# A change to a kernel

A Trainium2 kernel in Tile. Each change is traced through the code before it is run; then its result is given, and at the end why.

## The inputs

From the reference program:

~~~python
kernel_name = 'mk_adj_seq_d1_adj_256_870abe'
def setup_inputs(seed: int = 0):
    np.random.seed(seed)
    _w = jnp.asarray
    def _rec_inputs():
        import jax
        import jax.numpy as jnp
        _gk = jax.random.key(seed)
        x = -9.806e-05 + 1 * jax.random.normal(jax.random.fold_in(_gk, 1), (16, 1024, 256), jnp.float32)
        _a = jax.random.bernoulli(jax.random.fold_in(_gk, 2), 0.00390625, (1024, 1024))
        _a = jnp.logical_or(_a, jnp.swapaxes(_a, -1, -2))
        _a = jnp.logical_or(_a, jnp.eye(1024, dtype=bool))
        _af = _a.astype(jnp.float32)
        _af = _af * jax.random.uniform(jax.random.fold_in(_gk, 3), (1024, 1024), jnp.float32, 0.05, 0.189921)
        adj = _af
        return x, adj
    x, adj = _rec_inputs()
    def _L0_gnn_setup():
        import jax, jax.numpy as jnp
        import numpy as np
        B, C, D = (16, 128, 256)
        key = jax.random.key(seed)
        ks = jax.random.split(key, 12)
        s = 0.05
        return {'h_t': jax.random.normal(ks[0], (B, C, D), jnp.float32), 'A_a': jax.random.normal(ks[1], (C, C), jnp.float32) * s, 'A_m': jax.random.normal(ks[2], (C, C), jnp.float32) * s, 'W1': jax.random.normal(ks[3], (2 * D, D), jnp.float32) * s, 'b1': jax.random.normal(ks[4], (D,), jnp.float32) * s, 'W2': jax.random.normal(ks[5], (D, 1), jnp.float32) * s, 'b2': jax.random.normal(ks[6], (1,), jnp.float32) * s, 'Wa': jax.random.normal(ks[7], (D, D), jnp.float32) * s, 'ba': jax.random.normal(ks[8], (D,), jnp.float32) * s, 'Wm': jax.random.normal(ks[9], (D, D), jnp.float32) * s, 'bm': jax.random.normal(ks[10], (D,), jnp.float32) * s, 'beta1': jnp.float32(1.0), 'beta2': jnp.float32(1.0), 'beta3': jnp.float32(1.0)}
    _L0_gnn_all = _L0_gnn_setup()
    _L0_gnn_in = {k: v for k, v in _L0_gnn_all.items() if k in ('W1', 'b1', 'W2', 'b2', 'Wa', 'ba', 'Wm', 'bm', 'beta1', 'beta2', 'beta3', )}
    del _L0_gnn_all
    return {
        "x": x,
        "adj": adj,
        "L0_gnn_W1": _L0_gnn_in["W1"],
        "L0_gnn_b1": _L0_gnn_in["b1"],
        "L0_gnn_W2": _L0_gnn_in["W2"],
        "L0_gnn_b2": _L0_gnn_in["b2"],
        "L0_gnn_Wa": _L0_gnn_in["Wa"],
        "L0_gnn_ba": _L0_gnn_in["ba"],
        "L0_gnn_Wm": _L0_gnn_in["Wm"],
        "L0_gnn_bm": _L0_gnn_in["bm"],
        "L0_gnn_beta1": _L0_gnn_in["beta1"],
        "L0_gnn_beta2": _L0_gnn_in["beta2"],
        "L0_gnn_beta3": _L0_gnn_in["beta3"],
    }
~~~

## The kernel

This version passes the check below.

~~~python
from contextlib import ExitStack
import concourse.bass as bass
import concourse.tile as tile
from concourse import bass_isa, mybir
from concourse._compat import with_exitstack
FP = mybir.dt.float32
FR = mybir.dt.float32r
I32 = mybir.dt.int32
AF = mybir.ActivationFunctionType
ALU = mybir.AluOpType
AX = mybir.AxisListType
P = 128
@with_exitstack
def kernel_body(
    ctx: ExitStack,
    tc: tile.TileContext,
    x: bass.AP,
    xT: bass.AP,
    adj: bass.AP,
    adjT: bass.AP,
    W1: bass.AP,
    b1: bass.AP,
    W2: bass.AP,
    b2: bass.AP,
    Wa: bass.AP,
    ba: bass.AP,
    Wm: bass.AP,
    bm: bass.AP,
    beta1: bass.AP,
    beta2: bass.AP,
    beta3: bass.AP,
    out: bass.AP,
):
    nc = tc.nc
    B, N, D = x.shape
    NT = N // P
    DC = D // P
    GB = 4
    NG = B // GB
    GD = GB * D
    W = 64
    NW = P // W
    TW = 5
    E = TW * P
    S = 24
    V = 32
    LO = [0, 6, 20, 32, 32]
    RC = 5 + S
    BIG = float(N * N)
    assert D == 256 and DC == 2 and NW == 2 and S % 8 == 0
    const = ctx.enter_context(tc.tile_pool(name="const", bufs=1))
    dram = ctx.enter_context(tc.tile_pool(name="dram", bufs=1, space=bass.MemoryType.DRAM))
    table = [dram.tile([N, 2 * GD], FP, name=f"table{g}") for g in range(NG)]
    adj_flat = adjT.rearrange("v (u one) -> (v u) one", one=1)
    x_rows = x.rearrange("b n d -> n b d")
    xT_rows = xT.rearrange("b (c p) n -> p (b c) n", p=P)
    def load_rows(src, n, name):
        t = const.tile([P, n], FP, name=name)
        nc.scalar.dma_start(t, bass.AP(tensor=src.tensor, offset=src.offset, ap=[[0, P], [1, n]]))
        return t
    def load_weights(src, name):
        t = const.tile([P, DC, D], FP, name=name)
        nc.scalar.dma_start(t, src.rearrange("(c p) k -> p c k", p=P))
        return t
    w_u = load_weights(W1[0:D], "w_u")
    w_v = load_weights(W1[D:2 * D], "w_v")
    b1_b = load_rows(b1, D, "b1_b")
    w2_b = load_rows(W2, D, "w2_b")
    b2_b = load_rows(b2, 1, "b2_b")
    def fixed(shape, name, dt=FP):
        return const.tile(shape, dt, name=name)
    ones = fixed([P, 2], "ones")
    nc.vector.memset(ones[:, 0:1], 1.0)
    nc.vector.memset(ones[:, 1:2], -1.0)
    ukey = fixed([P, N], "ukey")
    nc.vector.tensor_tensor_scan(ukey, ones[:, 0:1].to_broadcast([P, N]), ones[:, 1:2].to_broadcast([P, N]),
                                 float(N + 1), ALU.mult, ALU.add)
    upto = fixed([P, E], "upto")
    nc.vector.tensor_scalar(upto, ukey[:, :E], -1.0, float(N), ALU.mult, ALU.add)
    rows32 = fixed([P, 32], "rows32")
    nc.vector.transpose(rows32, upto[:, :32])
    row = rows32[:, 0:1]
    for q in range(1, P // 32):
        sl = slice(32 * q, 32 * q + 32)
        nc.vector.tensor_scalar(row[sl], row[sl], float(32 * q), None, ALU.add)
    late = fixed([P, 1], "late")
    nc.vector.tensor_scalar(late, row, float(W), None, ALU.is_ge)
    soon = fixed([P, 1], "soon")
    nc.vector.tensor_scalar(soon, row, float(W), None, ALU.is_lt)
    inw = fixed([P, 1], "inw")
    nc.vector.scalar_tensor_tensor(inw, late, -float(W), row, ALU.mult, ALU.add)
    since = fixed([P, 1], "since")
    until = fixed([P, 1], "until")
    hit = fixed([P, 1], "hit")
    nc.vector.memset(since, 0.0)
    nc.vector.memset(until, float(P))
    for lo in LO[1:]:
        nc.vector.tensor_scalar(hit, inw, float(lo), float(P), ALU.is_ge, ALU.mult)
        nc.vector.tensor_tensor(until, until, hit, ALU.add)
    for lo in LO[:-1]:
        nc.vector.tensor_scalar(hit, inw, float(lo + V), float(P), ALU.is_ge, ALU.mult)
        nc.vector.tensor_tensor(since, since, hit, ALU.add)
    ahead = fixed([P, P], "ahead")
    nc.vector.tensor_scalar(ahead[:, :W], upto[:, :W], row, None, ALU.is_gt)
    nc.vector.tensor_scalar(ahead[:, W:], upto[:, W:P], row, late, ALU.is_gt, ALU.mult)
    slot_of = fixed([P, NW, TW], "slot_of")
    for w in range(NW):
        nc.vector.tensor_scalar(slot_of[:, w, :], upto[:, :TW], float(P), row, ALU.mult, ALU.add)
    swap = fixed([P, P], "swap", FR)
    for w in range(NW):
        nc.vector.tensor_scalar(swap[:, w * W:(w + 1) * W], upto[:, (1 - w) * W:(2 - w) * W], row, None, ALU.is_equal)
    ident = fixed([P, P], "ident")
    nc.vector.tensor_scalar(ident, upto[:, :P], row, None, ALU.is_equal)
    place = fixed([P, NW, TW, V], "place")
    for w in range(NW):
        for j in range(TW):
            nc.vector.tensor_scalar(place[:, w, j, :], upto[:, :V], float(LO[j]), None, ALU.add)
    slot, nth = upto, upto[:, :S]
    unit = fixed([P, P], "unit", FR)
    nc.vector.tensor_scalar(unit, upto[:, :P], 0.0, None, ALU.is_ge)
    edge = fixed([P, 1], "edge")
    nc.vector.tensor_scalar(edge, inw, 0.0, None, ALU.is_equal)
    def spread(parts, v):
        nc.vector.tensor_copy(parts, v)
        nc.vector.tensor_tensor(parts[W:], v[W:], parts[W:].bitcast(FP), ALU.subtract)
        nc.vector.tensor_scalar(parts, parts.bitcast(FP), edge, None, ALU.mult)
    b1_p = fixed([P, D], "b1_p", FR)
    spread(b1_p, b1_b)
    bias_p = fixed([P, D], "bias_p", FR)
    uidx = const.tile([P, NT * NW, TW], I32, name="uidx")
    vidx = const.tile([P, NT * NW, TW], I32, name="vidx")
    val = const.tile([P, NT * NW, TW], FP, name="val")
    onehot = const.tile([P, NT * NW, TW, V], mybir.dt.bfloat16, name="onehot")
    whose = const.tile([P, NT * NW, E], mybir.dt.uint8, name="whose")
    thr = const.tile([P, NT], FP, name="thr")
    rest = const.tile([P, NT], FP, name="rest")
    nc.gpsimd.memset(val, 0.0)
    turns = const.tile([P, NT + 1], I32, name="turns")
    main = ctx.enter_context(ExitStack())
    gat = main.enter_context(tc.tile_pool(name="gat", bufs=1))
    one = main.enter_context(tc.tile_pool(name="one", bufs=1))
    big = main.enter_context(tc.tile_pool(name="big", bufs=2))
    hts = main.enter_context(tc.tile_pool(name="hts", bufs=NT + 2))
    wk = main.enter_context(tc.tile_pool(name="wk", bufs=3))
    psc = main.enter_context(tc.tile_pool(name="psc", bufs=2, space=bass.MemoryType.PSUM))
    psa = main.enter_context(tc.tile_pool(name="psa", bufs=1, space=bass.MemoryType.PSUM))
    psm = main.enter_context(tc.tile_pool(name="psm", bufs=2, space=bass.MemoryType.PSUM))
    def small(name):
        return psm.tile([P, 512], FP, name="misc")
    def aside(vt):
        return psc.tile([P, GD], FP, name="pc") if vt < EARLY else small("pl")
    def lists(vt):
        key = big.tile([P, N], FP, name="key", bufs=2)
        nc.sync.dma_start(key, adjT[vt * P:(vt + 1) * P, :])
        yield
        R = wk.tile([P, RC], FP, name="R", bufs=2)
        top = R[:, 5:5 + S]
        count = wk.tile([P, 1], FP, name="count", bufs=2)
        unread = one.tile([P, N], mybir.dt.uint8, name="unread")
        nc.vector.scalar_tensor_tensor(key, key, 0.0, ukey, ALU.not_equal, ALU.mult)
        nc.scalar.activation(unread, key, AF.Sign, accum_out=count)
        for s in range(0, S, 8):
            yield
            nc.vector.max(top[:, s:s + 8], key)
            if s + 8 < S:
                nc.vector.scalar_tensor_tensor(key, key, top[:, s + 7:s + 8], key, ALU.is_lt, ALU.mult)
        used = wk.tile([P, S], FP, name="used", bufs=2)
        nc.vector.tensor_scalar(used, top, 0.0, None, ALU.is_gt, ALU.add, accum_out=R[:, 0:1])
        nc.vector.tensor_scalar(R[:, 2:3], row, float(N), float(vt * P * N), ALU.mult, ALU.add)
        nc.vector.memset(R[:, 3:4], 1.0)
        nc.vector.tensor_copy(R[:, 4:5], inw)
        yield
        pw = aside(vt)
        nc.tensor.matmul(pw[:, 0:1], ahead, R[:, 0:1], start=True, stop=True)
        yield
        first = R[:, 1:2]
        nc.vector.tensor_copy(first, pw[:, 0:1])
        held = wk.tile([P, 1], FP, name="held", bufs=2)
        nc.vector.tensor_scalar(held, first, -1.0, until, ALU.mult, ALU.add)
        nc.vector.tensor_scalar(held, held, 0.0, R[:, 0:1], ALU.max, ALU.min)
        nc.vector.scalar_tensor_tensor(held, first, since, held, ALU.is_ge, ALU.mult)
        nc.vector.tensor_tensor(R[:, 0:1], held, first, ALU.add)
        nc.vector.tensor_tensor(rest[:, vt:vt + 1], count, held, ALU.subtract)
        mark = big.tile([P, E], FP, name="made")
        nc.vector.tensor_scalar(mark, slot, R[:, 0:1], None, ALU.is_lt)
        none = wk.tile([P, 1], FP, name="none", bufs=2)
        nc.vector.tensor_scalar(none, held, 0.0, float(N + 1), ALU.is_equal, ALU.mult)
        nc.vector.tensor_scalar(held, held, -1.0, None, ALU.add)
        nc.vector.scalar_tensor_tensor(mark, slot, first, mark, ALU.is_ge, ALU.mult)
        last = wk.tile([P, 1], FP, name="last", bufs=2)
        nc.vector.scalar_tensor_tensor(used, nth, held, top, ALU.is_equal, ALU.mult, accum_out=last)
        nc.vector.tensor_tensor(thr[:, vt:vt + 1], last, none, ALU.add)
        yield
        RR = wk.tile([P, NW, RC], FP, name="RR", bufs=2)
        few = wk.tile([P, E], mybir.dt.uint8, name="few", bufs=2)
        nc.scalar.copy(few, mark)
        for w, mine in enumerate((soon, late)):
            nc.vector.tensor_scalar(RR[:, w, :], R, mine, None, ALU.mult)
            for h in range(2):
                nc.sync.dma_start(whose[h * W:(h + 1) * W, vt * NW + w, :], few[w * W:(w + 1) * W])
        pe = aside(vt)
        for j in range(TW):
            nc.tensor.matmul(pe[:, j * NW * RC:(j + 1) * NW * RC], mark[:, j * P:(j + 1) * P],
                             RR.rearrange("p w r -> p (w r)"), start=True, stop=True)
        yield
        M = NW * TW
        L = wk.tile([P, M, RC], FP, name="L", bufs=2)
        nc.scalar.copy(L.rearrange("p (w j) r -> p w j r", w=NW),
                       pe[:, :M * RC].rearrange("p (j w r) -> p w j r", w=NW, r=RC))
        yield
        s_of = wk.tile([P, M], FP, name="s_of", bufs=2)
        nc.vector.tensor_tensor(s_of, slot_of.rearrange("p w j -> p (w j)"), L[:, :, 1], ALU.subtract)
        eq = wk.tile([P, M, S], FP, name="eq", bufs=1)
        nc.vector.tensor_tensor(eq, nth.unsqueeze(1).to_broadcast([P, M, S]),
                                s_of.unsqueeze(2).to_broadcast([P, M, S]), ALU.is_equal)
        nc.vector.tensor_tensor(eq, eq, L[:, :, 5:], ALU.mult)
        k_of = wk.tile([P, M], FP, name="k_of", bufs=2)
        nc.vector.tensor_reduce(k_of, eq, AX.X, ALU.add)
        sl = slice(vt * NW, (vt + 1) * NW)
        nc.vector.tensor_scalar(uidx[:, sl].rearrange("p w j -> p (w j)"), k_of, -1.0, float(N), ALU.mult, ALU.add)
        nc.vector.tensor_tensor(k_of, L[:, :, 2], k_of, ALU.subtract)
        nc.vector.scalar_tensor_tensor(k_of, L[:, :, 3], -BIG, k_of, ALU.mult, ALU.add)
        nc.vector.tensor_scalar(vidx[:, sl].rearrange("p w j -> p (w j)"), k_of, BIG + N, None, ALU.add)
        nc.vector.tensor_tensor(onehot[:, sl].rearrange("p w j v -> p (w j) v"),
                                place.rearrange("p w j v -> p (w j) v"),
                                L[:, :, 4:5].to_broadcast([P, M, V]), ALU.is_equal)
        wanted.extend((i, j) for i in range(vt * NW, (vt + 1) * NW) for j in range(TW))
    wanted = []
    def fetch_val(n):
        for i, j in wanted[:n]:
            nc.gpsimd.indirect_dma_start(
                out=val[:, i, j:j + 1], out_offset=None, in_=adj_flat,
                in_offset=bass.IndirectOffsetOnAxis(ap=vidx[:, i, j:j + 1], axis=0),
                bounds_check=N * N - 1, oob_is_err=False)
        del wanted[:n]
    longest = const.tile([P, NT], FP, name="longest")
    def count_rest():
        most = const.tile([P, 1], FP, name="most")
        nc.vector.tensor_reduce(most, longest, AX.X, ALU.max)
        nc.vector.tensor_copy(turns[:, :NT], longest)
        nc.vector.tensor_copy(turns[:, NT:], most)
    due = {}
    def after(step, f):
        due.setdefault(step, []).append(f)
    hTs = {}
    def load_hT(k):
        g, nt = divmod(k, NT)
        hTs[k] = hts.tile([P, GB, DC, P], FP, name="hT")
        nc.sync.dma_start(hTs[k].rearrange("p b c n -> p (b c) n"),
                          xT_rows[:, g * GB * DC:(g + 1) * GB * DC, nt * P:(nt + 1) * P])
    def copy_h(k):
        g, nt = divmod(k, NT)
        nc.scalar.dma_start(table[g][nt * P:(nt + 1) * P, GD:].rearrange("n (b d) -> n b d", b=GB),
                            x_rows[nt * P:(nt + 1) * P, g * GB:(g + 1) * GB, :])
    def half_product(p, hT, wt, h, begun):
        for bb in range(2):
            for i in range(DC):
                nc.tensor.matmul(p[:, bb * D:(bb + 1) * D], hT[:, 2 * h + bb, i, :], wt[:, i, :],
                                 start=(i == 0 and not begun), stop=(i == DC - 1), skip_group_check=begun)
    def add_row(p, parts):
        nc.tensor.matmul(p, unit, parts.unsqueeze(1).to_broadcast([P, 2, D]),
                         start=True, stop=False, skip_group_check=True)
    def rows(k):
        g, nt = divmod(k, NT)
        tab = big.tile([P, GD], FP, name="tab")
        for h in range(2):
            step = yield
            c = slice(2 * h * D, (2 * h + 2) * D)
            p = small("p")
            half_product(p, hTs[k], w_u, h, False)
            nc.scalar.copy(tab[:, c], p)
        after(step + 1, lambda: nc.sync.dma_start(table[g][nt * P:(nt + 1) * P, :GD], tab))
    cuts = {}
    def halves(k):
        X = cuts[k] = big.tile([P, NW, GD], FR, name="X")
        low = one.tile([P, GD], FR, name="low")
        for h in range(2):
            step = yield
            c = slice(2 * h * D, (2 * h + 2) * D)
            p = small("p")
            add_row(p, b1_p)
            half_product(p, hTs[k], w_v, h, True)
            nc.scalar.copy(X[:, 0, c], p)
            after(step + 1, lambda c=c, p=p: nc.vector.tensor_tensor(
                low[:, c], p, X[:, 0, c].bitcast(FP), ALU.subtract))
        yield
        nc.scalar.copy(X[W:, 1, :], X[W:, 0, :].bitcast(FP))
        for h in range(2):
            yield
            c = slice(2 * h * D, (2 * h + 2) * D)
            pl = small("pl")
            nc.tensor.matmul(pl, swap, low[:, c], start=True, stop=True)
            for w in range(NW):
                s = slice((1 - w) * W, (2 - w) * W)
                nc.scalar.copy(X[s, w, c], pl[s])
    NF = 5
    fetched = []
    for i in range(NF):
        t = gat.tile([P, 2 * GD], FP, name=f"fetched{i}")
        nc.gpsimd.memset(t, 0.0)
        fetched.append(t)
    def chain(*gens):
        for gen in gens:
            yield from gen
    EARLY = 3
    engines = mybir.EngineType
    main.enter_context(tc.manual_schedule(
        engines={engines.PE, engines.DVE, engines.Activation, engines.Pool, engines.SP}))
    def do(step):
        for f in due.pop(step, ()):
            f()
    def go(gen, step):
        try:
            gen.send(step)
        except StopIteration:
            pass
    pair = [lists(0), lists(1)]
    next(pair[0])
    load_hT(0)
    next(pair[1])
    load_hT(1)
    made, at = 2, 0
    OP = 2 * NT
    piece = parts = None
    for m in range(OP):
        step = m - OP - 10
        k, h = divmod(m, 2)
        if h == 0:
            if k + 2 < NT:
                load_hT(k + 2)
            copy_h(k)
            piece = rows(k)
            next(piece)
        go(piece, step)
        if m in (4, 5, 6, 10, 11):
            if m == 4:
                parts = halves(0)
                next(parts)
            go(parts, step)
        for _ in range((m + 1) * 10 * EARLY // OP - m * 10 * EARLY // OP):
            i = at % 2 if pair[at % 2] else (at + 1) % 2
            at += 1
            if pair[i] and next(pair[i], 0) == 0:
                pair[i] = lists(made) if made < EARLY else None
                made += 1
                if pair[i]:
                    next(pair[i])
                if made == 3:
                    fetch_val(2)
        do(step)
        if m == OP - 6:
            w_a = load_weights(Wa, "w_a")
            w_m = load_weights(Wm, "w_m")
            bias = load_rows(bm, D, "bias")
            ba_b = load_rows(ba, D, "ba_b")
            be1 = load_rows(beta1, 1, "be1")
            be2 = load_rows(beta2, 1, "be2")
            be3 = load_rows(beta3, 1, "be3")
    for i in range(2):
        for _ in pair[i] or ():
            pass
    do(-10)
    load_hT(NT)
    copy_h(NT)
    def scale_late():
        nc.vector.tensor_scalar(ba_b, ba_b, be2, None, ALU.mult)
        nc.vector.scalar_tensor_tensor(bias, bias, be3, ba_b, ALU.mult, ALU.add)
        spread(bias_p, bias)
        nc.vector.tensor_scalar(w_a, w_a, be2, None, ALU.mult)
        nc.vector.tensor_scalar(w_m, w_m, be3, None, ALU.mult)
    after(3, scale_late)
    T = TW * NW
    BS = NG * NT
    def where(n):
        k, s = divmod(n, T)
        g, vt = divmod(k, NT)
        w, j = divmod(s, TW)
        return k, g, vt, w, j
    marks, pcs, accs, hbs, LTs, lefts = {}, {}, {}, {}, {}, {}
    def fetch(n):
        k, g, vt, w, j = where(n)
        nc.gpsimd.indirect_dma_start(
            out=fetched[n % NF], out_offset=None, in_=table[g],
            in_offset=bass.IndirectOffsetOnAxis(ap=uidx[:, vt * NW + w, j:j + 1], axis=0),
            bounds_check=N - 1, oob_is_err=False)
    def load_mark(q):
        marks[q] = big.tile([P, E], FR, name="mark")
        nc.scalar.copy(marks[q], whose[:, q % (NT * NW), :])
    def expand(n):
        k, g, vt, w, j = where(n)
        pcs[n] = psc.tile([P, GD], FP, name="pc")
        for h in range(2):
            c = slice(2 * h * D, (2 * h + 2) * D)
            nc.tensor.matmul(pcs[n][:, c], marks[n // TW][:, j * P:(j + 1) * P], cuts[k][:, w, c],
                             start=True, stop=True)
    def left_adj(n):
        k, g, vt, w, j = where(n)
        i = vt * NW + w
        lefts[n] = wk.tile([P, 1 + GB, V], FP, name="left")
        nc.scalar.activation(lefts[n][:, 0, :], onehot[:, i, j, :], AF.Copy, scale=val[:, i, j:j + 1])
    def gate(n):
        k, g, vt, w, j = where(n)
        t = big.tile([P, GB, D], FP, name="t")
        nc.vector.tensor_tensor(t, fetched[n % NF][:, :GD].rearrange("p (b d) -> p b d", b=GB),
                                pcs.pop(n).rearrange("p (b d) -> p b d", b=GB), ALU.add)
        sc = wk.tile([P, GB], FP, name="sc")
        for b in range(GB):
            nc.vector.scalar_tensor_tensor(t[:, b, :], t[:, b, :], 0.0, w2_b,
                                           ALU.max, ALU.mult, accum_out=sc[:, b:b + 1])
        gt = wk.tile([P, GB], FP, name="gt")
        nc.scalar.activation(gt, sc, AF.Sigmoid, bias=b2_b)
        for b in range(GB):
            nc.scalar.activation(lefts[n][:, 1 + b, :], lefts[n][:, 0, :], AF.Copy, scale=gt[:, b:b + 1])
    def aggregate(n):
        k, g, vt, w, j = where(n)
        if j == 0:
            accs[n // TW] = psa.tile([P, GB, DC, 2, W], FP, name="acc")
        left, f, acc = lefts.pop(n), fetched[n % NF], accs[n // TW]
        for b in range(GB):
            for c in range(DC):
                d = GD + b * D + c * P
                nc.tensor.matmul(acc[:, b, c, :, LO[j]:LO[j] + V], f[:, d:d + P], left[:, 0:b + 2:b + 1, :],
                                 start=(j == 0 and b % 2 == 0 and c == 0), stop=(j == TW - 1),
                                 skip_group_check=True)
    def window_end(q, step):
        k, w = divmod(q, NW)
        acc = accs.pop(q)
        if w == 0:
            LTs[k] = big.tile([P, GB * DC, 2, P], FP, name="LT")
        LT = LTs[k]
        v = slice(w * W, (w + 1) * W)
        for h in range(2):
            i = slice(h * GB * DC // 2, (h + 1) * GB * DC // 2)
            nc.scalar.copy(LT[:, i, :, v], acc[:, h * GB // 2:(h + 1) * GB // 2].rearrange("p b c k v -> p (b c) k v"))
        def times_h():
            nc.vector.tensor_tensor(LT[:, :, 0, v], LT[:, :, 0, v],
                                    hTs[k].rearrange("p b c n -> p (b c) n")[:, :, v], ALU.mult)
            if w == NW - 1:
                del hTs[k]
        after(step + 1, times_h)
    def block_end(k):
        g, vt = divmod(k, NT)
        hb = hbs[k]
        for h in range(2):
            for bb in range(2):
                step = yield
                if bb == 0:
                    pz = small("pz")
                    add_row(pz, bias_p)
                b = 2 * h + bb
                for i, wt in enumerate((w_m, w_a)):
                    for c in range(DC):
                        nc.tensor.matmul(pz[:, bb * D:(bb + 1) * D], LTs[k][:, b * DC + c, i, :], wt[:, c, :],
                                         start=False, stop=(i == 1 and c == DC - 1), skip_group_check=True)
            def add(h=h, pz=pz):
                nc.vector.scalar_tensor_tensor(hb[:, 2 * h:2 * h + 2, :], hb[:, 2 * h:2 * h + 2, :], be1,
                                               pz.rearrange("p (b d) -> p b d", b=2), ALU.mult, ALU.add)
            after(step + 1, add)
        after(step + 2, lambda: nc.sync.dma_start(
            out[g * GB:(g + 1) * GB, vt * P:(vt + 1) * P, :].rearrange("b p d -> p b d"), hb))
        del hbs[k], LTs[k]
    more = chain(*[lists(vt) for vt in range(EARLY, NT)])
    end = parts = piece = None
    load_mark(0)
    for n in range(2):
        expand(n)
    left_adj(0)
    for n in range(NF):
        fetch(n)
        fetch_val(2)
    total = BS * T
    for n in range(total + T):
        k, s = divmod(n, T)
        g, vt = divmod(k, NT)
        if s == 0 and k < BS:
            hbs[k] = big.tile([P, GB, D], FP, name="h_blk")
            nc.sync.dma_start(hbs[k], x_rows[vt * P:(vt + 1) * P, g * GB:(g + 1) * GB, :])
        if 1 <= n <= total:
            aggregate(n - 1)
            fetch_val(2)
            if n - 1 + NF < total:
                fetch(n - 1 + NF)
            if n % TW == 0:
                window_end(n // TW - 1, n)
        if n < total:
            gate(n)
            if n + 1 < total:
                left_adj(n + 1)
        if n % TW == 1 and n // TW + 1 < total // TW:
            load_mark(n // TW + 1)
        do(n)
        if 0 < n < total:
            next(more, None)
        if s in (2, 3, 4, 5) and 0 < k <= BS:
            if s == 2:
                end = block_end(k - 1)
                next(end)
            go(end, n)
        if k + 1 < BS and s in (0, 1, 3, 6, 7):
            if s == 0:
                parts = halves(k + 1)
                next(parts)
            go(parts, n)
        if s == 2 and k + NT + 1 < NG * NT:
            load_hT(k + NT + 1)
            copy_h(k + NT + 1)
        if n in (2, 3) or s in (8, 9) and k + NT + 1 < NG * NT:
            if s in (2, 8):
                piece = rows(NT if s == 2 else k + NT + 1)
                next(piece)
            go(piece, n)
        if n + 2 < total:
            expand(n + 2)
        if n == 60:
            nc.gpsimd.partition_all_reduce(longest, rest, P, bass_isa.ReduceOp.max)
            after(n + 12, count_rest)
    assert not due and next(more, None) is None
    main.close()
    any_left = nc.values_load(turns[0:1, NT:NT + 1], min_val=0, max_val=N,
                              skip_runtime_bounds_check_because="a count of at most N")
    with tc.If(any_left > 0):
        with ExitStack() as s2:
            fb = s2.enter_context(tc.tile_pool(name="fb", bufs=1))
            fw = s2.enter_context(tc.tile_pool(name="fw", bufs=2))
            fps = s2.enter_context(tc.tile_pool(name="fps", bufs=1, space=bass.MemoryType.PSUM))
            for vt in range(NT):
                hb = fb.tile([P, B, D], FP, name="fb_h")
                nc.sync.dma_start(hb, x_rows[vt * P:(vt + 1) * P, :, :])
                pvb = fb.tile([P, B, D], FP, name="fb_pv")
                for b in range(B):
                    hT = fw.tile([P, DC, P], FP, name="fb_hT")
                    nc.sync.dma_start(hT, xT_rows[:, b * DC:(b + 1) * DC, vt * P:(vt + 1) * P])
                    pp = fps.tile([P, D], FP, name="fb_pp")
                    for c in range(DC):
                        nc.tensor.matmul(pp, hT[:, c, :], w_v[:, c, :], start=(c == 0), stop=(c == DC - 1))
                    nc.vector.tensor_tensor(pvb[:, b, :], pp, b1_b, ALU.add)
                adj_b = fb.tile([P, N], FP, name="fb_adj")
                nc.sync.dma_start(adj_b, adjT[vt * P:(vt + 1) * P, :])
                key = fb.tile([P, N], FP, name="fb_key")
                nc.vector.scalar_tensor_tensor(key, adj_b, 0.0, ukey, ALU.not_equal, ALU.mult)
                nc.vector.scalar_tensor_tensor(key, key, thr[:, vt:vt + 1], key, ALU.is_lt, ALU.mult)
                am = fb.tile([P, 2, B, D], FP, name="fb_am")
                nc.vector.memset(am, 0.0)
                f = fb.tile([P, 2 * GD], FP, name="fb_f")
                nc.vector.memset(f, 0.0)
                n_turns = nc.values_load(turns[0:1, vt:vt + 1], min_val=0, max_val=N,
                                         skip_runtime_bounds_check_because="a count of at most N")
                with tc.For_i(0, n_turns, 1):
                    top = fw.tile([P, 8], FP, name="fb_top")
                    nc.vector.max(top, key)
                    idx = fw.tile([P, 1], I32, name="fb_idx")
                    nc.vector.tensor_scalar(idx, top[:, 0:1], -1.0, float(N), ALU.mult, ALU.add)
                    v1 = fw.tile([P, 1], FP, name="fb_val")
                    pick = fw.tile([P, N], FP, name="fb_pick", bufs=1)
                    nc.vector.scalar_tensor_tensor(pick, ukey, top[:, 0:1], adj_b, ALU.is_equal, ALU.mult,
                                                   accum_out=v1)
                    nc.vector.scalar_tensor_tensor(key, key, top[:, 0:1], key, ALU.is_lt, ALU.mult)
                    for g in range(NG):
                        nc.gpsimd.indirect_dma_start(
                            out=f, out_offset=None, in_=table[g],
                            in_offset=bass.IndirectOffsetOnAxis(ap=idx, axis=0),
                            bounds_check=N - 1, oob_is_err=False)
                        sc = fw.tile([P, GB], FP, name="fb_sc")
                        for b in range(GB):
                            hid = fw.tile([P, D], FP, name="fb_hid")
                            nc.vector.tensor_tensor(hid, f[:, b * D:(b + 1) * D], pvb[:, g * GB + b, :], ALU.add)
                            nc.vector.scalar_tensor_tensor(hid, hid, 0.0, w2_b, ALU.max, ALU.mult,
                                                           accum_out=sc[:, b:b + 1])
                        wt = fw.tile([P, GB], FP, name="fb_wt")
                        nc.scalar.activation(wt, sc, AF.Sigmoid, bias=b2_b)
                        nc.vector.tensor_scalar(wt, wt, v1, None, ALU.mult)
                        for b in range(GB):
                            hu = f[:, GD + b * D:GD + (b + 1) * D]
                            gb = g * GB + b
                            nc.vector.scalar_tensor_tensor(am[:, 0, gb, :], hu, v1, am[:, 0, gb, :],
                                                           ALU.mult, ALU.add)
                            nc.vector.scalar_tensor_tensor(am[:, 1, gb, :], hu, wt[:, b:b + 1], am[:, 1, gb, :],
                                                           ALU.mult, ALU.add)
                nc.vector.tensor_tensor(am[:, 0], am[:, 0], hb, ALU.mult)
                ob = out[:, vt * P:(vt + 1) * P, :].rearrange("b p d -> p b d")
                nc.sync.dma_start(hb, ob)
                for b in range(B):
                    pt = fps.tile([P, 2, DC, P], FP, name="fb_pt")
                    lt = fw.tile([P, 2, DC, P], FP, name="fb_lt")
                    for k in range(2):
                        for c in range(DC):
                            nc.tensor.transpose(pt[:, k, c, :], am[:, k, b, c * P:(c + 1) * P], ident)
                    nc.vector.tensor_copy(lt, pt)
                    pz = fps.tile([P, D], FP, name="fb_pz")
                    for k, w in enumerate((w_m, w_a)):
                        for c in range(DC):
                            nc.tensor.matmul(pz, lt[:, k, c, :], w[:, c, :],
                                             start=(k == 0 and c == 0), stop=(k == 1 and c == DC - 1))
                    nc.vector.tensor_tensor(hb[:, b, :], pz, hb[:, b, :], ALU.add)
                nc.sync.dma_start(ob, hb)
_W = ["W1", "b1", "W2", "b2", "Wa", "ba", "Wm", "bm", "beta1", "beta2", "beta3"]
_OUTS = [((16, 1024, 256), "float32")]
def kernel(**inputs):
    import numpy as _np
    import concourse.bacc as _bacc
    import concourse.tile as _tile
    from concourse import mybir as _mybir
    from concourse.bass_utils import run_bass_kernel_spmd as _run
    nc = _bacc.Bacc("TRN2", target_bir_lowering=False, num_devices=1)
    x, adj = _np.asarray(inputs["x"]), _np.asarray(inputs["adj"])
    laid = {"x": x, "xT": x.transpose(0, 2, 1), "adj": adj, "adjT": adj.T}
    for name in _W:
        a = _np.asarray(inputs["L0_gnn_" + name])
        laid[name] = a if name in ("W1", "Wa", "Wm") else a.reshape(-1)
    arrays, args = {}, []
    for name, a in laid.items():
        a = _np.ascontiguousarray(a)
        arrays[f"in_{name}_dram"] = a
        args.append(nc.dram_tensor(f"in_{name}_dram", a.shape, _mybir.dt.from_np(a.dtype), kind="ExternalInput").ap())
    for i, (shape, dtype) in enumerate(_OUTS):
        dt = _mybir.dt.from_np(_np.dtype(dtype))
        args.append(nc.dram_tensor(f"out_{i}_dram", shape, dt, kind="ExternalOutput").ap())
    with _tile.TileContext(nc) as tc:
        kernel_body(tc, *args)
    r = _run(nc, [arrays], core_ids=[0])
    return r.results[0]["out_0_dram"]
~~~

## The check

Each version is built for the chip and then run in the instruction-level simulator with its race detector on. The run must end, and the outputs must be finite and agree with the reference within bounds. A version can fail by a data race, a semaphore race, a deadlock, NaN or inf, wrong values, a read of memory that it has not written, or a refusal by the build. The simulator fills memory that was never written with NaN and refuses most reads of bytes that still belong to an earlier tile. Tile gives a tile its slot at its first write; tiles of one tag take their slots in the order in which the code first writes them, while other ready work may be reordered; a deadlock over slots is found when the kernel is built.

## Change 1, to the kernel above

~~~diff
--- before.py
+++ after.py
@@ -44,7 +44,8 @@
     E = TW * P
     S = 24
     V = 32
-    LO = [0, 6, 20, 32, 32]
+    HALVES = [[0], [0], [0, 1], [1], [1]]
+    OFF = [0, V, 2 * V, 4 * V, 5 * V, 6 * V]
     RC = 5 + S
     BIG = float(N * N)
     assert D == 256 and DC == 2 and NW == 2 and S % 8 == 0
@@ -53,7 +54,7 @@
     table = [dram.tile([N, 2 * GD], FP, name=f"table{g}") for g in range(NG)]
     adj_flat = adjT.rearrange("v (u one) -> (v u) one", one=1)
     x_rows = x.rearrange("b n d -> n b d")
-    xT_rows = xT.rearrange("b (c p) n -> p (b c) n", p=P)
+    xT_rows = xT.rearrange("b (c p) n -> p b c n", p=P)
     def load_rows(src, n, name):
         t = const.tile([P, n], FP, name=name)
         nc.scalar.dma_start(t, bass.AP(tensor=src.tensor, offset=src.offset, ap=[[0, P], [1, n]]))
@@ -89,20 +90,29 @@
     nc.vector.tensor_scalar(soon, row, float(W), None, ALU.is_lt)
     inw = fixed([P, 1], "inw")
     nc.vector.scalar_tensor_tensor(inw, late, -float(W), row, ALU.mult, ALU.add)
+    upper = fixed([P, 1], "upper")
+    nc.vector.tensor_scalar(upper, inw, float(V), None, ALU.is_ge)
+    lower = fixed([P, 1], "lower")
+    nc.vector.tensor_scalar(lower, inw, float(V), None, ALU.is_lt)
+    MID = TW // 2
+    until = fixed([P, 1], "until")
+    nc.vector.tensor_scalar(until, upper, float((TW - 1 - MID) * P), float((MID + 1) * P), ALU.mult, ALU.add)
     since = fixed([P, 1], "since")
-    until = fixed([P, 1], "until")
-    hit = fixed([P, 1], "hit")
-    nc.vector.memset(since, 0.0)
-    nc.vector.memset(until, float(P))
-    for lo in LO[1:]:
-        nc.vector.tensor_scalar(hit, inw, float(lo), float(P), ALU.is_ge, ALU.mult)
-        nc.vector.tensor_tensor(until, until, hit, ALU.add)
-    for lo in LO[:-1]:
-        nc.vector.tensor_scalar(hit, inw, float(lo + V), float(P), ALU.is_ge, ALU.mult)
-        nc.vector.tensor_tensor(since, since, hit, ALU.add)
+    nc.vector.tensor_scalar(since, upper, float(MID * P), None, ALU.mult)
+    base = fixed([P, 1], "base")
+    nc.vector.tensor_scalar(base, upper, float(E), None, ALU.mult)
     ahead = fixed([P, P], "ahead")
-    nc.vector.tensor_scalar(ahead[:, :W], upto[:, :W], row, None, ALU.is_gt)
-    nc.vector.tensor_scalar(ahead[:, W:], upto[:, W:P], row, late, ALU.is_gt, ALU.mult)
+    below = fixed([P, P], "below")
+    hv = fixed([P, 2 * NW, 1], "hv")
+    for q in range(2 * NW):
+        nc.vector.tensor_tensor(hv[:, q, :], late if q // 2 else soon, upper if q % 2 else lower, ALU.mult)
+    nc.vector.memset(below, 0.0)
+    for q in range(2 * NW):
+        c = slice(q * V, (q + 1) * V)
+        nc.vector.tensor_scalar(ahead[:, c], upto[:, c], row, hv[:, q, :], ALU.is_le if q % 2 else ALU.is_gt, ALU.mult)
+        if q % 2:
+            nc.vector.tensor_scalar(ahead[:, c], ahead[:, c], -1.0, None, ALU.mult)
+            nc.vector.tensor_copy(below[:, c], hv[:, q - 1, :].to_broadcast([P, V]))
     slot_of = fixed([P, NW, TW], "slot_of")
     for w in range(NW):
         nc.vector.tensor_scalar(slot_of[:, w, :], upto[:, :TW], float(P), row, ALU.mult, ALU.add)
@@ -111,10 +121,8 @@
         nc.vector.tensor_scalar(swap[:, w * W:(w + 1) * W], upto[:, (1 - w) * W:(2 - w) * W], row, None, ALU.is_equal)
     ident = fixed([P, P], "ident")
     nc.vector.tensor_scalar(ident, upto[:, :P], row, None, ALU.is_equal)
-    place = fixed([P, NW, TW, V], "place")
-    for w in range(NW):
-        for j in range(TW):
-            nc.vector.tensor_scalar(place[:, w, j, :], upto[:, :V], float(LO[j]), None, ALU.add)
+    place = fixed([P, 2, V], "place")
+    nc.vector.tensor_copy(place.rearrange("p k v -> p (k v)"), upto[:, :W])
     slot, nth = upto, upto[:, :S]
     unit = fixed([P, P], "unit", FR)
     nc.vector.tensor_scalar(unit, upto[:, :P], 0.0, None, ALU.is_ge)
@@ -130,7 +138,7 @@
     uidx = const.tile([P, NT * NW, TW], I32, name="uidx")
     vidx = const.tile([P, NT * NW, TW], I32, name="vidx")
     val = const.tile([P, NT * NW, TW], FP, name="val")
-    onehot = const.tile([P, NT * NW, TW, V], mybir.dt.bfloat16, name="onehot")
+    onehot = const.tile([P, NT * NW, OFF[TW]], mybir.dt.bfloat16, name="onehot")
     whose = const.tile([P, NT * NW, E], mybir.dt.uint8, name="whose")
     thr = const.tile([P, NT], FP, name="thr")
     rest = const.tile([P, NT], FP, name="rest")
@@ -172,13 +180,16 @@
         yield
         pw = aside(vt)
         nc.tensor.matmul(pw[:, 0:1], ahead, R[:, 0:1], start=True, stop=True)
+        nc.tensor.matmul(pw[:, 1:2], below, R[:, 0:1], start=True, stop=True)
         yield
         first = R[:, 1:2]
-        nc.vector.tensor_copy(first, pw[:, 0:1])
+        nc.vector.tensor_tensor(first, pw[:, 0:1], base, ALU.add)
+        from_ = wk.tile([P, 1], FP, name="from", bufs=2)
+        nc.vector.tensor_tensor(from_, pw[:, 1:2], since, ALU.max)
         held = wk.tile([P, 1], FP, name="held", bufs=2)
         nc.vector.tensor_scalar(held, first, -1.0, until, ALU.mult, ALU.add)
         nc.vector.tensor_scalar(held, held, 0.0, R[:, 0:1], ALU.max, ALU.min)
-        nc.vector.scalar_tensor_tensor(held, first, since, held, ALU.is_ge, ALU.mult)
+        nc.vector.scalar_tensor_tensor(held, first, from_, held, ALU.is_ge, ALU.mult)
         nc.vector.tensor_tensor(R[:, 0:1], held, first, ALU.add)
         nc.vector.tensor_tensor(rest[:, vt:vt + 1], count, held, ALU.subtract)
         mark = big.tile([P, E], FP, name="made")
@@ -197,7 +208,7 @@
         for w, mine in enumerate((soon, late)):
             nc.vector.tensor_scalar(RR[:, w, :], R, mine, None, ALU.mult)
             for h in range(2):
-                nc.sync.dma_start(whose[h * W:(h + 1) * W, vt * NW + w, :], few[w * W:(w + 1) * W])
+                nc.scalar.dma_start(whose[h * W:(h + 1) * W, vt * NW + w, :], few[w * W:(w + 1) * W])
         pe = aside(vt)
         for j in range(TW):
             nc.tensor.matmul(pe[:, j * NW * RC:(j + 1) * NW * RC], mark[:, j * P:(j + 1) * P],
@@ -221,9 +232,13 @@
         nc.vector.tensor_tensor(k_of, L[:, :, 2], k_of, ALU.subtract)
         nc.vector.scalar_tensor_tensor(k_of, L[:, :, 3], -BIG, k_of, ALU.mult, ALU.add)
         nc.vector.tensor_scalar(vidx[:, sl].rearrange("p w j -> p (w j)"), k_of, BIG + N, None, ALU.add)
-        nc.vector.tensor_tensor(onehot[:, sl].rearrange("p w j v -> p (w j) v"),
-                                place.rearrange("p w j v -> p (w j) v"),
-                                L[:, :, 4:5].to_broadcast([P, M, V]), ALU.is_equal)
+        col = L.rearrange("p (w j) r -> p w j r", w=NW)
+        for q in range(2):
+            j = slice(q * MID, q * MID + MID + 1)
+            nc.vector.tensor_tensor(
+                onehot[:, sl, q * 3 * V:(q + 1) * 3 * V].rearrange("p w (j v) -> p w j v", j=3),
+                place[:, q, :].unsqueeze(1).unsqueeze(1).to_broadcast([P, NW, 3, V]),
+                col[:, :, j, 4:5].to_broadcast([P, NW, 3, V]), ALU.is_equal)
         wanted.extend((i, j) for i in range(vt * NW, (vt + 1) * NW) for j in range(TW))
     wanted = []
     def fetch_val(n):
@@ -245,9 +260,10 @@
     hTs = {}
     def load_hT(k):
         g, nt = divmod(k, NT)
-        hTs[k] = hts.tile([P, GB, DC, P], FP, name="hT")
-        nc.sync.dma_start(hTs[k].rearrange("p b c n -> p (b c) n"),
-                          xT_rows[:, g * GB * DC:(g + 1) * GB * DC, nt * P:(nt + 1) * P])
+        hTs[k] = hts.tile([P, 2, DC, 2, P], FP, name="hT")
+        for a in range(2):
+            nc.sync.dma_start(hTs[k][:, a].rearrange("p c b n -> p b c n"),
+                              xT_rows[:, g * GB + 2 * a:g * GB + 2 * a + 2, :, nt * P:(nt + 1) * P])
     def copy_h(k):
         g, nt = divmod(k, NT)
         nc.scalar.dma_start(table[g][nt * P:(nt + 1) * P, GD:].rearrange("n (b d) -> n b d", b=GB),
@@ -255,7 +271,7 @@
     def half_product(p, hT, wt, h, begun):
         for bb in range(2):
             for i in range(DC):
-                nc.tensor.matmul(p[:, bb * D:(bb + 1) * D], hT[:, 2 * h + bb, i, :], wt[:, i, :],
+                nc.tensor.matmul(p[:, bb * D:(bb + 1) * D], hT[:, h, i, bb, :], wt[:, i, :],
                                  start=(i == 0 and not begun), stop=(i == DC - 1), skip_group_check=begun)
     def add_row(p, parts):
         nc.tensor.matmul(p, unit, parts.unsqueeze(1).to_broadcast([P, 2, D]),
@@ -376,7 +392,7 @@
         g, vt = divmod(k, NT)
         w, j = divmod(s, TW)
         return k, g, vt, w, j
-    marks, pcs, accs, hbs, LTs, lefts = {}, {}, {}, {}, {}, {}
+    marks, pcs, accs, evs, hbs, LTs, lefts = {}, {}, {}, {}, {}, {}, {}
     def fetch(n):
         k, g, vt, w, j = where(n)
         nc.gpsimd.indirect_dma_start(
@@ -396,8 +412,11 @@
     def left_adj(n):
         k, g, vt, w, j = where(n)
         i = vt * NW + w
-        lefts[n] = wk.tile([P, 1 + GB, V], FP, name="left")
-        nc.scalar.activation(lefts[n][:, 0, :], onehot[:, i, j, :], AF.Copy, scale=val[:, i, j:j + 1])
+        m = len(HALVES[j])
+        lefts[n] = wk.tile([P, m, GB, 2, V], FP, name=f"left{m}", bufs=3 if m == 1 else 1)
+        nc.scalar.activation(lefts[n][:, :m, :, 0, :],
+                             onehot[:, i, OFF[j]:OFF[j + 1]].rearrange("p (q v) -> p q v", q=m).unsqueeze(2)
+                             .to_broadcast([P, m, GB, V]), AF.Copy, scale=val[:, i, j:j + 1])
     def gate(n):
         k, g, vt, w, j = where(n)
         t = big.tile([P, GB, D], FP, name="t")
@@ -410,31 +429,41 @@
         gt = wk.tile([P, GB], FP, name="gt")
         nc.scalar.activation(gt, sc, AF.Sigmoid, bias=b2_b)
         for b in range(GB):
-            nc.scalar.activation(lefts[n][:, 1 + b, :], lefts[n][:, 0, :], AF.Copy, scale=gt[:, b:b + 1])
+            m = len(HALVES[j])
+            nc.scalar.activation(lefts[n][:, :m, b, 1, :], lefts[n][:, :m, b, 0, :], AF.Copy, scale=gt[:, b:b + 1])
     def aggregate(n):
         k, g, vt, w, j = where(n)
-        if j == 0:
-            accs[n // TW] = psa.tile([P, GB, DC, 2, W], FP, name="acc")
-        left, f, acc = lefts.pop(n), fetched[n % NF], accs[n // TW]
-        for b in range(GB):
-            for c in range(DC):
-                d = GD + b * D + c * P
-                nc.tensor.matmul(acc[:, b, c, :, LO[j]:LO[j] + V], f[:, d:d + P], left[:, 0:b + 2:b + 1, :],
-                                 start=(j == 0 and b % 2 == 0 and c == 0), stop=(j == TW - 1),
+        left, f = lefts.pop(n), fetched[n % NF]
+        for i, q in enumerate(HALVES[j]):
+            first = j == (MID if q else 0)
+            if first:
+                accs[q] = psa.tile([P, 2, D], FP, name=f"acc{q}")
+            for b in range(GB):
+                half, pair = b % 2, b // 2
+                nc.tensor.matmul(accs[q][half * 2 * V:(half + 1) * 2 * V, pair, :],
+                                 left[:, i, b].rearrange("p k v -> p (k v)"), f[:, GD + b * D:GD + (b + 1) * D],
+                                 start=(first and pair == 0), stop=(j == (TW - 1 if q else MID)),
                                  skip_group_check=True)
-    def window_end(q, step):
-        k, w = divmod(q, NW)
-        acc = accs.pop(q)
-        if w == 0:
-            LTs[k] = big.tile([P, GB * DC, 2, P], FP, name="LT")
+    def half_end(n, q):
+        evs[q] = one.tile([P, 2, D], FP, name=f"ev{q}")
+        nc.scalar.copy(evs[q], accs.pop(q))
+    def turn_over(k, w, q, step):
+        if w == 0 and q == 0:
+            LTs[k] = one.tile([P, 2, DC, 2, 2, P], FP, name="LT")
         LT = LTs[k]
+        pt = small("pt")
+        ev = evs.pop(q)
+        for i in range(4):
+            pair, c = divmod(i, DC)
+            nc.tensor.transpose(pt[:, i * P:(i + 1) * P], ev[:, pair, c * P:(c + 1) * P], ident)
+        v = slice(w * W + q * V, w * W + (q + 1) * V)
+        nc.scalar.copy(LT.rearrange("p a c b k v -> p (a c b k) v")[:, :, v], pt.rearrange("p (i v) -> p i v", v=V))
+        if not q:
+            return
         v = slice(w * W, (w + 1) * W)
-        for h in range(2):
-            i = slice(h * GB * DC // 2, (h + 1) * GB * DC // 2)
-            nc.scalar.copy(LT[:, i, :, v], acc[:, h * GB // 2:(h + 1) * GB // 2].rearrange("p b c k v -> p (b c) k v"))
         def times_h():
-            nc.vector.tensor_tensor(LT[:, :, 0, v], LT[:, :, 0, v],
-                                    hTs[k].rearrange("p b c n -> p (b c) n")[:, :, v], ALU.mult)
+            m = LT.rearrange("p a c b k v -> p (a c b) k v")[:, :, 0, v]
+            nc.vector.tensor_tensor(m, m, hTs[k].rearrange("p a c b n -> p (a c b) n")[:, :, v], ALU.mult)
             if w == NW - 1:
                 del hTs[k]
         after(step + 1, times_h)
@@ -447,10 +476,9 @@
                 if bb == 0:
                     pz = small("pz")
                     add_row(pz, bias_p)
-                b = 2 * h + bb
                 for i, wt in enumerate((w_m, w_a)):
                     for c in range(DC):
-                        nc.tensor.matmul(pz[:, bb * D:(bb + 1) * D], LTs[k][:, b * DC + c, i, :], wt[:, c, :],
+                        nc.tensor.matmul(pz[:, bb * D:(bb + 1) * D], LTs[k][:, h, c, bb, i, :], wt[:, c, :],
                                          start=False, stop=(i == 1 and c == DC - 1), skip_group_check=True)
             def add(h=h, pz=pz):
                 nc.vector.scalar_tensor_tensor(hb[:, 2 * h:2 * h + 2, :], hb[:, 2 * h:2 * h + 2, :], be1,
@@ -480,8 +508,8 @@
             fetch_val(2)
             if n - 1 + NF < total:
                 fetch(n - 1 + NF)
-            if n % TW == 0:
-                window_end(n // TW - 1, n)
+            if n % TW in (0, MID + 1):
+                half_end(n - 1, 0 if n % TW else 1)
         if n < total:
             gate(n)
             if n + 1 < total:
@@ -491,12 +519,19 @@
         do(n)
         if 0 < n < total:
             next(more, None)
-        if s in (2, 3, 4, 5) and 0 < k <= BS:
-            if s == 2:
+        if s == 1 and k > 0:
+            turn_over(k - 1, 1, 1, n)
+        if s in (3, 4, 5, 6) and 0 < k <= BS:
+            if s == 3:
                 end = block_end(k - 1)
                 next(end)
             go(end, n)
-        if k + 1 < BS and s in (0, 1, 3, 6, 7):
+        if s == 7 and k < BS:
+            turn_over(k, 0, 0, n)
+            turn_over(k, 0, 1, n)
+        if s == 9 and k < BS:
+            turn_over(k, 1, 0, n)
+        if k + 1 < BS and s in (0, 2, 4, 5, 7):
             if s == 0:
                 parts = halves(k + 1)
                 next(parts)
@@ -529,7 +564,7 @@
                 pvb = fb.tile([P, B, D], FP, name="fb_pv")
                 for b in range(B):
                     hT = fw.tile([P, DC, P], FP, name="fb_hT")
-                    nc.sync.dma_start(hT, xT_rows[:, b * DC:(b + 1) * DC, vt * P:(vt + 1) * P])
+                    nc.sync.dma_start(hT, xT_rows[:, b, :, vt * P:(vt + 1) * P])
                     pp = fps.tile([P, D], FP, name="fb_pp")
                     for c in range(DC):
                         nc.tensor.matmul(pp, hT[:, c, :], w_v[:, c, :], start=(c == 0), stop=(c == DC - 1))
~~~

### Trace

1. The diff, hunk by hunk.
 - `LO` is replaced by `HALVES`, `OFF`.
 - `xT_rows` becomes 4-D.
 - New constants are `upper, lower, base, below, hv`; `since`, `until` and `ahead` are rebuilt.
 - `place` shrinks to [P,2,V]; `onehot` becomes [P,16,192] bf16.
 - `lists`: a second `pw` column, `from_`, the `whose` DMAs on the scalar queue, a new `onehot` write.
 - `hT` is [P,2,DC,2,P], loaded by two DMAs.
 - `left` is split into tags `left1` (3 slots) and `left2` (1 slot).
 - `acc` becomes `acc0`, `acc1`, one bank each.
 - `window_end` becomes `half_end` (`ev0`, `ev1`) and `turn_over`, which takes `small("pt")` from the `misc` tag.
 - `LT` moves to `one`, with one slot.
 - The main loop has new step numbers for `block_end`, `halves` and `turn_over`.
 - The fallback index of `xT_rows` changes.

2. List packing. For lower rows `ahead` is "m > k", a prefix sum. For upper rows it is -1 times "m <= k", so `first` = 640 minus the counts from m on. Upper rows therefore fill down from slot 640, with `until` 640 and `since` 256; lower rows have `until` 384. `from_` is the larger of `since` and the window's lower total, so upper slots cannot overlap lower ones. A dropped row has `held` 0, an empty mark and a nonzero `rest`, which the fallback handles. Closed by `ALU.is_ge, ALU.mult` with `from_`.

3. `onehot`. q=0 writes j=0,1,2 at 0,32,64; q=1 writes j=2,3,4 at 96,128,160. `OFF` reads 0, 32, 64..127, 128, 160. These agree, and every column is written. Unused slots have zero `val` through `nc.gpsimd.memset(val, 0.0)`.

4. Aggregation. Does a `start` clear a live sum? b=0 starts rows 0-63 and b=1 rows 64-127; b=2 and b=3 use the other columns without start. The Trainium skill's PSUM page says `first_mm` clears the bits of the bank over the quadrants written, so pair 1 overwrites on its first write and adds later. Output is [64,256] at partition 0 or 64, which is legal.

5. Layout. A transposed `ev` gives columns (half,k,v) at index i = pair*2+c; `pt` grouped by 32 is (pair,c,half,k), which is LT's `(a c b k)`. `block_end` reads `[:, h, c, bb, i, :]`, and `hT` uses the same (a c b) order. Values agree.

6. Reuse of `ev`, `acc`, `LT`. `ev0` is written at n%5=3, thus s=3 and 8, and transposed at s=7 and 9. `ev1` is written at s=5 and the next s=0, transposed at s=7 and s=1. `LT(k)` is first written at s=7; `block_end(k-1)` ends at s=6. `acc0` is copied at n%5=3, before its next start at n%5=1. `times_h` for w=1 runs at s=2, before `block_end` at s=3 and before that step's `load_hT`. All close.

7. Space. PSUM: psc 4 banks, psa 2, psm 2, total 8 as before. SBUF: `LT` -8 KiB, `ev` +4 KiB, `left` +3.1 KiB, `below` +0.5 KiB, `onehot` +1 KiB, `place` -1 KiB: no net growth. The new `hT` DMA has dims p, b, c, n on both sides; the Trainium skill does not say that four are too many for a plain DMA.

8. The `misc` tag. `small` always gives `name="misc"` from `psm`, `bufs=2`. Its users now are halves' `p` and `pl`, rows' `p`, `pz`, the new `pt`, and `pw`/`pe` of `lists` for vt >= 3. Under `manual_schedule` PE, DVE, Activation, Pool and SP keep code order. Can PE need a third slot while both releases lie behind it?

9. When the late lists use it. One `lists` has yields after the key DMA, three in the top loop, then after R, `pw`, thr, `pe` and `L`: nine. The end of one list and the start of the next share a `next`. With the first `next(more, None)` at n=1: `pw` at n=6,15,24,33,42; `pe` at n=8,17,26,35,44; the ACT copy `nc.scalar.copy(L...` at n=9,18,27,36,45.

10. First trip, n=8: `pe`, then one rows `p`; at n=9 the L copy is issued before `pt`. Closes. At n=15 (s=5): `pw`, `pz`, then halves' `pl`. `pl` needs `pw`'s slot, read on DVE at n=16. Ahead of that read stands gate(16), whose `pc` was expanded at n=14, and `do(16)` holds nothing for DVE. PE waits, then continues: no cycle.

11. n=17 (s=7): `pe`, then two `pt` and `pl1`. `pe` is held until ACT's copy at n=18. If slots rotate, the second `pt` needs `pe`'s slot while ACT's copy of that `pt` stands before the L copy, a cycle. If any free slot serves, it takes the first `pt`'s slot after ACT's copy and passes. This step depends on slot choice.

12. n=35: k=3, s=5, vt=6. `do(35)` adds the first `pz` and frees it. Then in code order: `next(more)` issues `pe`'s matmuls (slot one); `block_end(2)` with h=1, bb=0 does `pz = small("pz")` and `add_row` (slot two); `halves(4)`, at its fourth send (s=0,2,4,5), does `pl = small("pl")` and `nc.tensor.matmul(pl, swap, ...)`, which needs a third.

13. Which release can come?
 - `pe` is freed by ACT's L copy at n=36. On ACT, halves' `nc.scalar.copy(X[s, w, c], pl[s])` of n=35 stands before it and waits for the `pl` matmul.
 - `pz` is freed by DVE's `add` in `do(37)`, which needs the bb=1 matmuls issued on PE at n=36, behind the stalled `pl` matmul.

 Both releases lie behind `pl`. PE waits on ACT or on itself, and ACT waits on PE: a cycle whichever slot is chosen.

14. Did the earlier timing avoid this? There halves ran at s=0,1,3,6,7 and `block_end` at 2..5, so at s=5 neither took a `misc` tile, and `pe` at n=35 was alone. The new `s in (0, 2, 4, 5, 7)` puts `pl` and the shifted `pz` on the same step as `pe`.

15. Remaining places. n=6, 24, 26, 33, 42: at most two `misc` tiles are live, and the next one comes after their reads. n=44 (s=4): `pe` beside the held `pz`, no third; at n=45 the `add` and the L copy come first. `whose` on the scalar queue follows the ACT copy that writes `few`; its readers come many steps later.

16. Weighing. Values, layout and space hold. The cycle at n=35 exists under any slot policy and in the fixed engine orders, so it is certain; the one at n=17 is possible earlier. A refusal of the 4-D DMA is the only rival, and nothing printed supports it. The forecast is a deadlock over the two `misc` slots, found when the kernel is built.

Verdict before the run: it deadlocks (chance of passing: 4 in 100).

### Result

The version deadlocked.

~~~text
DeadlockException: Deadlock detected!
Tile misc_2343 (needed by I-2344, InstMatmult from kernel.py::308) is waiting for a slot of tag 'misc' (without tag= or offset=, a tile's tag is its name) of pool 'psm' (bufs=2); all of that tag's slots are held by misc_2331, misc_2337.
If the tiles on a line above must be live at the same time, raise bufs= for their tag or give some of them another tag.
  line 653, in kernel: with _tile.TileContext(nc) as tc:
~~~

## Trying a fix

Steps 12 and 13 found this fault. At n=35 `misc_2331` is `pe` (five matmuls follow), `misc_2337` is `pz` (`add_row` and four matmuls), and `misc_2343` is `pl`, whose `swap` matmul is I-2344 at line 308. The repair must move `pl` off s=5.

~~~diff
--- before.py
+++ after.py
@@ -532,5 +532,5 @@
         if s == 9 and k < BS:
             turn_over(k, 1, 0, n)
-        if k + 1 < BS and s in (0, 2, 4, 5, 7):
+        if k + 1 < BS and s in (0, 2, 4, 7, 8):
             if s == 0:
                 parts = halves(k + 1)
~~~

The `pl` tiles move to s=7 and s=8. By then both `pz` adds are issued, and at n=17 and n=8 only `pe` stays held while ACT frees the other slot in order. `expand` at s=8 still follows the last copies into `X`, and no space total changes. The risk is a data race or wrong values that the deadlock hid, or a cycle through the later `X`; neither shows in the code. Chance of passing: 84 in 100.

The patched version was refused by the build.

~~~text
ValueError: Unable to balance aps with more than 3 dims for APs hT_185 and in_xT_dram with shapes [128, 2, 2, 128] and [128, 4, 1, 128]; aps [[1024, 128], [128, 2], [256, 2], [1, 128]] and [[1024, 128], [131072, 4], [1, 1], [1, 128]]
  Generated at kernel.py:265
  line 653, in kernel: with _tile.TileContext(nc) as tc:
~~~

### A second try, on top of the first

The deadlock no longer appears. The build now refuses a DMA, a fault that the first one hid. The message names line 265, the `dma_start` of `load_hT`. Its `hT_185` side is permuted to p, b, c, n: the steps are 1024, 128, 256 and 1. There b steps 128 and c steps 256, so the two cannot merge. On the `in_xT_dram` side b steps twice c's 131072, so they do merge, into `[131072, 4]`. Matching the two sides needs four dimensions, and the message allows three. The change's `rearrange("p c b n -> p b c n")` over the new order of `hT` set this off. Step 7 had let four pass. A repair must fix either b or c in each transfer. Fixing c keeps the layout that `half_product` and `times_h` read. The fallback load already fixes b.

~~~diff
--- before.py
+++ after.py
@@ -263,6 +263,7 @@
         hTs[k] = hts.tile([P, 2, DC, 2, P], FP, name="hT")
         for a in range(2):
-            nc.sync.dma_start(hTs[k][:, a].rearrange("p c b n -> p b c n"),
-                              xT_rows[:, g * GB + 2 * a:g * GB + 2 * a + 2, :, nt * P:(nt + 1) * P])
+            for c in range(DC):
+                nc.sync.dma_start(hTs[k][:, a, c],
+                                  xT_rows[:, g * GB + 2 * a:g * GB + 2 * a + 2, c, nt * P:(nt + 1) * P])
     def copy_h(k):
         g, nt = divmod(k, NT)
~~~

Each `hT` transfer now has only p, b and n on both sides, three dimensions, and the four transfers of a tile cover every (a, c) pair once. The layout and the SBUF total stay the same. The count of loads per tile rises from two to four on the same queue, before any reader. What remains is a race or wrong values that no run has yet reached, which the trace found none of. Chance of passing: 86 in 100.

The patched version passed the check.

The run confirms the two patches together: the check ends with no fault; the patched version was not run on a chip. Both cure their faults. Given up are the single DMA per half tile, which is now two, and the step between the last `pl` and the `expand` that reads `X`. Two readings are too strong: "must move `pl` off s=5", as moving `pe` or `pz` could serve too, and "must fix either b or c", as a mergeable `hT` order could serve too.

## Why change 1 failed

The rule comes from the check's account of tiles and the kernel's `manual_schedule`: a first write waits for a free slot of its tag, and when all of that tag's slots are held and the release of each lies behind that write in the kept engine orders, none comes free. Before the change `halves` took no `misc` tile at s=5, so `pe` and the held `pz` filled both slots and no third was asked for.

The second fault has another rule, from the second message: the two sides of one DMA, once matched, may need no more than three dimensions. The old single load was safe because b and c lay in the same order on both sides and merged.

On a chip. The build stops while the instructions are being ordered, so no program exists and nothing reaches a chip.

The trace in hindsight. Steps 12 and 13 decided it: the stalled matmul and the two held slots match the message. The message does not name the blocked releases, which follow from the code.

Step 14 is false in "`pe` at n=35 was alone". In the passing kernel `pz` was taken at s=4 (n=34) and its `add` ran in `do(36)`, so two were live. No third tile was taken there at s=5, and `pz`'s bb=1 matmuls were issued at that same step, so its release was not behind a later tile.

Step 11's doubt about n=17 is settled: the stall is on the swap matmul at line 308, while n=17 would stall on a transpose, so any free slot served.

Step 7 left the 4-D `hT` DMA open, and step 16 set its refusal aside as unsupported. The second run showed that refusal once the deadlock was gone, so the version held two faults and the forecast named the one that the build met first. The patched version's pass bears out steps 4 to 6 on values and reuse, as far as the check reaches.

To carry over. When a change moves which loop step takes tiles of a shared tag under a fixed engine order, tabulate every user of the tag per step, including generators of another period (here nine against ten). For each tile beyond the tag's `bufs` (here a third), check that some held tile can be released: neither its last reader nor anything that reader needs may stand behind work that waits for the new tile. It may come later in the code, as `pw`'s read at n=16 does in step 10. When a change also permutes a DMA's layout, write out the steps of both sides, merge each side by itself, and count the dimensions left on each side once the two are matched.
